# A change to a kernel

A Trainium2 kernel in raw Bass. Each change is traced through the code before it is run; then its result is given, and at the end why.

## The inputs

From the reference program:

~~~python
kernel_name = 'mk_metaformer_d4_conv_nchw256_r4_7f0809'
~~~

The reference program's inputs, by name, type and shape:

~~~text
x: float32 [8, 64, 32, 32]
L0_conv_w_qkv: float32 [768, 64]
L0_conv_w_out: float32 [64, 256]
L0_conv_b_out: float32 [64]
L0_ffn_Wg: float32 [64, 8]
L0_ffn_bg: float32 [8]
L0_ffn_W1: float32 [8, 64, 256]
L0_ffn_b1: float32 [8, 256]
L0_ffn_W2: float32 [8, 256, 64]
L0_ffn_b2: float32 [8, 64]
L1_conv_W: float32 [64, 64]
L1_conv_b: float32 [64]
L1_ffn_gate_w: float32 [64, 8]
L1_ffn_gate_b: float32 [8]
L1_ffn_W1: float32 [8, 64, 128]
L1_ffn_b1: float32 [8, 128]
L1_ffn_W2: float32 [8, 128, 64]
L1_ffn_b2: float32 [8, 64]
L2_conv_ln_w: float32 [64]
L2_conv_ln_b: float32 [64]
L2_conv_skip_scale: float32 [1]
L2_conv_proj_w: float32 [64, 64]
L2_conv_proj_b: float32 [64]
L2_conv_W_in: float32 [8, 66]
L2_conv_conv_w: float32 [48, 1, 3]
L2_conv_conv_b: float32 [48]
L2_conv_dt_bias: float32 [2]
L2_conv_A_log: float32 [2]
L2_conv_D: float32 [2]
L2_conv_rms_w: float32 [16]
L2_conv_W_out: float32 [16, 8]
L2_ffn_Wg: float32 [64, 8]
L2_ffn_bg: float32 [8]
L2_ffn_W1: float32 [8, 64, 256]
L2_ffn_b1: float32 [8, 256]
L2_ffn_W2: float32 [8, 256, 64]
L2_ffn_b2: float32 [8, 64]
L3_conv_w_reduce: float32 [64, 64]
L3_conv_w_span: float32 [9, 64]
L3_conv_gamma: float32 [64]
L3_conv_beta: float32 [64]
L3_ffn_Wr: float32 [64, 8]
L3_ffn_br: float32 [8]
L3_ffn_ln_g: float32 [8, 64]
L3_ffn_ln_b: float32 [8, 64]
L3_ffn_W1: float32 [8, 64, 256]
L3_ffn_b1: float32 [8, 256]
L3_ffn_W2: float32 [8, 256, 64]
L3_ffn_b2: float32 [8, 64]
~~~

## The kernel

This version passes the check below. Parts that the changes do not touch are left out, as marked.

~~~python
from contextlib import ExitStack
import numpy as np
import concourse.bass as bass
# ... lines 4 to 9 stand in the diff
B, C, S = 8, 64, 1024
R = 2
P = R * C
Q = B // R
T = 512
NT = Q * S // T
E = 8
TOK = 128
NG = Q * S // TOK
JS = S // TOK
PARTS = 3
GW = PARTS * R * E
SPLIT, DM, DIN, DST, NH, HD = 8, 8, 16, 16, 2, 8
TAPS = 3
WIN3 = 9
# ... lines 25 to 30 stand in the diff
    sizes = [("ident", P), ("center", P), ("mean64", P), ("ones64", P), ("mean16", P),
             ("pairs", P), ("heads", P), ("rank", E), ("eps5", 1), ("eps6", 1), ("ones", P),
             ("l0_wkT", 256), ("l0_wvT", 256), ("l0_wq", 128), ("l0_woT", 128), ("l0_bo", 1),
             ("l1_wT", C), ("l1_b", C)]
    for name, blocks in HIDDEN.items():
        sizes += [(name + "_wg", R * E), (name + "_bg", E), (name + "_w1", E * blocks * 128),
                  (name + "_w2", E * blocks * C), (name + "_b1", E * blocks), (name + "_b2", E)]
    sizes += [("m_lnw", 1), ("m_lnb", 1), ("m_win", 4 * P), ("m_cw", TAPS * 3),
              ("m_cb", 3), ("m_wdt", Q * P), ("m_dtb", 1), ("m_alog", 1), ("m_d", 1),
              ("m_rms", 1), ("m_wout", C), ("m_skip", 1), ("m_proj", P), ("m_projb", 1),
              ("i_wr", P), ("i_ws", WIN3 * P), ("i_gamma", 1), ("i_beta", 1),
              ("l3_g", E), ("l3_b", E)]
    at, out = 0, {}
# ... lines 44 to 48 left out
class Count:
    def __init__(self, sem):
        self.sem, self.base = sem, 0
    def at(self, n):
        return n + self.base
class Chain:
    def __init__(self, eng, count, start=0):
        self.eng, self.count, self.start, self.n = eng, count, start, 0
    def step(self, ins):
        self.n += 1
        ins.then_inc(self.count.sem, 1)
        self.eng.wait_ge(self.count.sem, self.count.at(self.start + self.n))
def build(nc, x_dram, w_dram, sel_dram, out_dram, stages):
    ctx = ExitStack()
    with ctx:
# ... lines 64 to 66 left out
        def count(name):
            counts.append(Count(ctx.enter_context(nc.semaphore(name))))
            return counts[-1]
        X = sb("X", [P, Q * S])
        XN = sb("XN", [P, Q * S])
        W = sb("W", [P, NCOLS])
        SEL = sb("SEL", [P, E, P], BF16)
        IDB = sb("IDB", [P, P], BF16)
        ARENA = sb("ARENA", [P, 23600])
        ROWS = sb("ROWS", [P, 2 * S + 2 * P])
        scratch = [nc.dram_tensor(f"scratch_{k}", (B, P, S), FP32, kind="Internal").ap() for k in "zxbc"]
        ys_dram = nc.dram_tensor("scratch_y", (B, P, S), FP32, kind="Internal").ap()
        PS = ctx.enter_context(nc.psum_tensor("PS", [P, 8, T], FP32))
        def w(name, lo=0, hi=None, rows=slice(None)):
            at, n = COLS[name]
            return W[rows, at + lo:at + (n if hi is None else hi)]
        def apart(eng):
            eng.wait_ge(loaded.sem, CREDIT + 64)
        def half(r):
            return slice(r * C, (r + 1) * C)
        class Arena:
            def __init__(self):
                self.used = 0
            def take(self, *shape):
# ... lines 91 to 93 left out
                assert self.used <= 23600, self.used
                if len(shape) == 2:
                    ap = ap.rearrange("p (a b) -> p a b", b=shape[1])
                if len(shape) == 3:
                    ap = ap.rearrange("p (a b c) -> p a b c", b=shape[1], c=shape[2])
                return ap
        loaded = count("loaded")
        stored = count("stored")
        ln_centered = count("ln_centered")
        ln_squared = count("ln_squared")
        ln_varied = count("ln_varied")
        ln_log = count("ln_log")
# ... lines 106 to 119 stand in the diff
        e_wcopy = count("e_wcopy")
        e_out = count("e_out")
        e_scaled = count("e_scaled")
        e_added = count("e_added")
        e_fold = count("e_fold")
        a_b1 = count("a_b1")
        a_b1copy = count("a_b1copy")
        a_ctx = count("a_ctx")
        a_ctxcopy = count("a_ctxcopy")
# ... lines 129 to 201 left out
        with nc.Block() as block:
            @block.sync
            def _(sp):
                xv = x_dram.rearrange("(q r) c s -> (r c) q s", r=R)
                for r in range(R):
                    src = x_dram.rearrange("(q r) c s -> r c q s", r=R)[r]
                    sp.dma_start(X[half(r), :].rearrange("c (q s) -> c q s", q=Q), src).then_inc(loaded.sem, 16)
                sp.dma_start(W[:, :], w_dram).then_inc(loaded.sem, 16)
                sp.dma_start(SEL[:, :, :], sel_dram).then_inc(loaded.sem, 16)
                sp.wait_ge(loaded.sem, CREDIT + 64)
            @block.gpsimd
            def _(pool):
                for c in counts:
                    pool.sem_inc(c.sem, CREDIT)
# ... lines 216 to 218 left out
        with nc.Block() as block:
            @block.vector
            def _(dve):
                nc.vector.tensor_copy(IDB[:, :], w("ident")).then_inc(stored.sem, 1)
                dve.wait_ge(stored.sem, stored.at(1))
        def tile(buf, t):
            return buf[:, bass.ds(t * T, T)]
        def layer_norm(dst, src, eps, affine=None):
            a = Arena()
            SQ, LOG, INV, NRM = a.take(2, T), a.take(2, T), a.take(2, T), a.take(2, T)
            with nc.Block() as block:
                @block.tensor
                def _(pe):
                    with pe.Fori(0, NT // 2) as i:
                        for k in range(2):
                            pe.wait_ge(ln_normed.sem, ln_normed.at(i * 2 + (k - 1)))
                            nc.tensor.matmul(PS[:, k, :], w("center"), tile(src, i * 2 + k),
                                             start=True, stop=True).then_inc(ln_centered.sem, 1)
                        for k in range(2):
                            pe.wait_ge(ln_squared.sem, ln_squared.at(i * 2 + (k + 1)))
                            nc.tensor.matmul(PS[:, 2 + k, :], w("mean64"), SQ[:, k, :],
                                             start=True, stop=True).then_inc(ln_varied.sem, 1)
                @block.scalar
                def _(act):
                    act.preload_act_table_set(LN_EXP)
                    with act.Fori(0, NT // 2) as i:
                        for k in range(2):
                            act.wait_ge(ln_centered.sem, ln_centered.at(i * 2 + (k + 1)))
                            nc.scalar.activation(SQ[:, k, :], PS[:, k, :], ACT.Square)\
                                .then_inc(ln_squared.sem, 1)
                        for k in range(2):
                            act.wait_ge(ln_varied.sem, ln_varied.at(i * 2 + (k + 1)))
# ... lines 251 to 257 left out
                def _(dve):
                    with dve.Fori(0, NT // 2) as i:
                        for k in range(2):
                            dve.wait_ge(ln_inverted.sem, ln_inverted.at(i * 2 + (k + 1)))
                            if affine is None:
                                nc.vector.tensor_tensor(tile(dst, i * 2 + k), PS[:, k, :], INV[:, k, :],
                                                        ALU.mult).then_inc(ln_normed.sem, 1)
                            else:
                                nc.vector.tensor_tensor(NRM[:, k, :], PS[:, k, :], INV[:, k, :],
                                                        ALU.mult).then_inc(ln_scaled.sem, 1)
                                dve.wait_ge(ln_scaled.sem, ln_scaled.at(i * 2 + (k + 1)))
                                nc.vector.tensor_scalar(tile(dst, i * 2 + k), NRM[:, k, :], w(affine[0]),
                                                        w(affine[1]), ALU.mult, ALU.add)\
                                    .then_inc(ln_normed.sem, 1)
            for c in (ln_centered, ln_squared, ln_varied, ln_log, ln_inverted, ln_normed):
# ... lines 273 to 460 stand in the diff
            NM, SUM, GT, CT = a.take(2 * R), a.take(2 * R), a.take(2 * P), a.take(2 * R, P)
            B1S, MT = a.take(2 * R, C), a.take(C)
            NU = 2 * R
            def wide(bank, n=2):
                return PS[:, bank:bank + n, :].rearrange("p a b -> p (a b)")
            with nc.Block() as block:
                @block.sync
                def _(sp):
                    with sp.Fori(0, Q) as q:
                        sp.wait_ge(a_out.sem, a_out.at(q * 2))
                        sp.dma_start(XS, XN[:, bass.ds(q * S, S)]).then_inc(a_input.sem, 16)
                @block.tensor
                def _(pe):
                    mm = nc.tensor.matmul
                    with pe.Fori(0, Q) as q:
# ... lines 476 to 482 left out
                        def turn(u):
                            pe.wait_ge(a_exp.sem, a_exp.at(q * NU + (u + 1)))
                            pe.wait_ge(a_pt.sem, a_pt.at(q * NU + u))
                            for j in range(JS):
                                last = nc.tensor.transpose(PS[:, 4 + j // 4, (j % 4) * TOK:(j % 4 + 1) * TOK],
                                                           PC[:, u % 2, j * TOK:(j + 1) * TOK], w("ident"))
                            last.then_inc(a_turned.sem, 1)
# ... lines 490 to 536 left out
                def _(act):
                    act.preload_act_table_set(LN_EXP)
                    with act.Fori(0, Q) as q:
                        for u in range(NU):
# ... lines 541 to 544 left out
                            nc.scalar.activation(PC[:, u % 2, :], wide(2 * (u % 2)), ACT.Exp,
                                                 bias=NM[:, u:u + 1], accum_out=SUM[:, u:u + 1])\
# ... lines 547 to 552 left out
                def _(dve):
                    v = nc.vector
                    with dve.Fori(0, Q) as q:
# ... lines 556 to 559 left out
                        def keep(u):
                            r, b = divmod(u, 2)
                            dve.wait_ge(a_turned.sem, a_turned.at(q * NU + (u + 1)))
                            v.tensor_copy(PT[:, r, :, b * P:(b + 1) * P],
                                          wide(4).rearrange("p (j d) -> p j d", d=P)).then_inc(a_pt.sem, 1)
# ... lines 565 to 592 left out
        def similarity():
            a = Arena()
            XS, SQ, RN, XH = a.take(S), a.take(S), a.take(S), a.take(S)
            TT, RL, R2 = a.take(R, JS, C), a.take(R, S), a.take(R, S)
            with nc.Block() as block:
                @block.sync
                def _(sp):
                    with sp.Fori(0, Q) as q:
                        sp.wait_ge(s_mixed.sem, s_mixed.at(q * (JS * R)))
                        sp.dma_start(XS, XN[:, bass.ds(q * S, S)]).then_inc(s_input.sem, 16)
                @block.tensor
                def _(pe):
                    mm = nc.tensor.matmul
# ... lines 606 to 682 left out
        def mamba_project():
            a = Arena()
            XS, RAW, ACC, OUT = a.take(S), a.take(2, S + TAPS - 1), a.take(2, S), a.take(2, S)
# ... lines 686 to 689 left out
            with nc.Block() as block:
# ... lines 691 to 702 left out
                def _(pool):
                    nc.gpsimd.memset(RAW[:, :, 0:TAPS - 1], 0.0).then_inc(m_cleared.sem, 1)
                @block.tensor
                def _(pe):
                    mm = nc.tensor.matmul
# ... lines 708 to 721 left out
                def _(act):
# ... lines 723 to 734 left out
                    def silu(q, u):
                        r, k = UNITS[u]
                        act.wait_ge(m_stored[u % 2].sem, m_stored[u % 2].at((q * (NU // 2) + u // 2) * 16))
                        if k:
                            act.wait_ge(m_conv.sem, m_conv.at(q * NC + (r * 3 + k)))
                            f(OUT[:, u % 2, :], ACC[:, (r * 3 + k - 1) % 2, :], ACT.Silu,
                              bias=w("m_cb", k - 1, k)).then_inc(m_silu.sem, 1)
# ... lines 742 to 791 left out
        def mamba_scan():
            a = Arena()
            BT, CT = a.take(DST, TM), a.take(DST, TM)
# ... lines 795 to 800 left out
            for th in range(S // TM):
                now = slice(th * TM, (th + 1) * TM)
                with nc.Block() as block:
                    @block.sync
                    def _(sp):
                        for k, dst in ((2, BT), (3, CT)):
                            rows = scratch[k].rearrange("b (g n) s -> (b g) n s", n=DST)
# ... lines 808 to 838 left out
                    def _(dve):
                        v = nc.vector
                        dve.wait_ge(c_bc.sem, c_bc.at(4 * 16))
                        with dve.Fori(0, HD // 2) as i:
                            for k in range(2):
# ... lines 844 to 848 left out
                                def scan(n):
# ... lines 850 to 859 left out
                                def weigh(n):
                                    j = k * DST + n
                                    dve.wait_ge(c_scan.sem, c_scan.at(i * (2 * DST) + (j + 1)))
                                    dve.wait_ge(c_sum.sem, c_sum.at(i * (2 * DST) + max(j - 1, 0)))
                                    v.tensor_tensor(Z[:, j % 2, :], ST[:, j % 3, :], CT[:, n, :], ALU.mult)\
                                        .then_inc(c_z.sem, 1)
# ... lines 866 to 910 left out
        def mamba_gate():
            a = Arena()
            YL, XL, ZL, G, SQ, ROOT, YN = (a.take(R, S) for _ in range(7))
            WO = a.take(C)
            with nc.Block() as block:
                @block.sync
                def _(sp):
                    with sp.Fori(0, Q) as q:
                        for r in range(R):
                            sp.wait_ge(o_gated.sem, o_gated.at(q * R + r))
                            for src, dst in ((ys_dram, YL), (scratch[1], XL), (scratch[0], ZL)):
                                sp.dma_start(dst[:, r, :], src[bass.ds(q * R + r, 1), :, :]
                                             .rearrange("a p s -> (a p) s")).then_inc(o_input[r].sem, 16)
                @block.tensor
                def _(pe):
                    mm = nc.tensor.matmul
# ... lines 927 to 981 left out
                def _(pe):
                    with pe.Fori(0, NT // 2) as i:
                        for k in range(2):
                            t = i * 2 + k
                            pe.wait_ge(p_done.sem, p_done.at(t))
                            nc.tensor.matmul(PS[:, k, :], w("m_proj"), tile(XN, t), start=True, stop=True)\
                                .then_inc(p_out.sem, 1)
                @block.vector
                def _(dve):
                    with dve.Fori(0, NT // 2) as i:
                        for k in range(2):
                            t = i * 2 + k
                            dve.wait_ge(p_out.sem, p_out.at(t + 1))
                            nc.vector.scalar_tensor_tensor(tile(X, t), PS[:, k, :], w("m_projb"), tile(X, t),
                                                           ALU.add, ALU.add).then_inc(p_done.sem, 1)
        def involution():
            a = Arena()
            RR, RN = a.take(Q * S), a.take(Q * S)
            XP = a.take(PAD, PAD)
            TMP, SUM = a.take(2, T), a.take(2, T)
            TOTAL, NEGM, SS, SD, SCALE, SHIFT = (a.take(1) for _ in range(6))
            ROWS_T = T // IMG
            with nc.Block() as block:
                @block.tensor
                def _(pe):
                    mm = nc.tensor.matmul
# ... lines 1008 to 1014 left out
                def _(act):
# ... lines 1016 to 1022 left out
                    f(SD, PS[:, 0, 0:1], ACT.Sqrt, bias=w("eps5")).then_inc(b_total.sem, 1)
                    act.wait_ge(b_chain.sem, b_chain.at(5))
                    f(RN, RR, ACT.Relu, bias=SHIFT, scale=SCALE).then_inc(b_total.sem, 1)
# ... lines 1026 to 1037 left out
                def _(pool):
                    nc.gpsimd.memset(XP, 0.0).then_inc(b_cleared.sem, 1)
            with nc.Block() as block:
                @block.sync
                def _(sp):
                    with sp.Fori(0, Q) as q:
                        sp.wait_ge(i_scaled.sem, i_scaled.at(q * (2 * WIN3)))
                        sp.dma_start(XP[:, 1:1 + IMG, 1:1 + IMG],
                                     XN[:, bass.ds(q * S, S)].rearrange("p (a b) -> p a b", b=IMG))\
                            .then_inc(i_input.sem, 16)
# ... lines 1048 to 1087 left out
        def fold_gains():
            a = Arena()
            SHIFTED = a.take(E * 2)
            with nc.Block() as block:
                @block.tensor
                def _(pe):
                    for b in range(E * 2):
                        last = nc.tensor.matmul(PS[:, 0, b:b + 1], w("L3_w1", b * 128, (b + 1) * 128, slice(0, C)),
                                                w("l3_b", b // 2, b // 2 + 1, slice(0, C)), start=True, stop=True)
                    last.then_inc(f_shift.sem, 1)
                @block.vector
                def _(dve):
                    v = nc.vector
                    dve.wait_ge(f_shift.sem, f_shift.at(1))
                    v.tensor_tensor(w("L3_b1"), w("L3_b1"), PS[:, 0, 0:E * 2], ALU.add).then_inc(f_done.sem, 1)
                    for e in range(E):
                        v.tensor_scalar(w("L3_w1", e * 256, (e + 1) * 256), w("L3_w1", e * 256, (e + 1) * 256),
                                        w("l3_g", e, e + 1), None, ALU.mult).then_inc(f_done.sem, 1)
        for s in stages:
            if s == "ln6":
# ... lines 1108 to 1117 stand in the diff
                {"L0": linear_attention, "L1": similarity, "project": mamba_project, "scan": mamba_scan,
                 "mgate": mamba_gate, "mout": mamba_output, "L3": involution, "fold": fold_gains}[s]()
        with nc.Block() as block:
            @block.sync
            def _(sp):
                src = stages and stages[-1].startswith("ln") and XN or X
                for r in range(R):
                    dst = out_dram.rearrange("(q r) c s -> r c q s", r=R)[r]
# ... lines 1126 to 1132 stand in the diff
    W = _np.zeros((P, NCOLS), _np.float32)
    def put(name, a, rows=slice(None)):
        at, n = COLS[name]
        W[rows, at:at + n] = a.reshape(a.shape[0], n)
    p = _np.arange(P)
    eye = _np.eye(P, dtype=_np.float32)
    same = (p[:, None] // C == p[None, :] // C).astype(_np.float32)
    put("ident", eye)
    put("center", eye - same / C)
    put("mean64", same / C)
    put("ones64", same)
    put("mean16", (p[:, None] // DIN == p[None, :] // DIN).astype(_np.float32) / DIN)
    put("pairs", (p[:, None] % C == p[None, :] % C).astype(_np.float32) / (B * S))
    put("heads", (p[:, None] // 32 == p[None, :] // 32).astype(_np.float32))
    put("rank", _np.tile(_np.arange(E, 0, -1, dtype=_np.float32), (P, 1)))
# ... lines 1148 to 1166 left out
    for name, blocks in HIDDEN.items():
        g = {k: f[f"{name}_ffn_{k}"] for k in gates[name] + ("W1", "b1", "W2", "b2")}
        put(name + "_wg", diagonal(g[gates[name][0]], R))
        put(name + "_bg", _np.tile(g[gates[name][1]], (P, 1)))
# ... lines 1171 to 1203 left out
def selectors():
    import numpy as _np
    sel = _np.zeros((PARTS, R, E, E, R, C), _np.float32)
# ... lines 1207 to 1228 left out
~~~

## The check

Each version is built for the chip and then run in the instruction-level simulator with its race detector on. The run must end, and the outputs must be finite and agree with the reference within bounds. A version can fail by a data race, a semaphore race, a deadlock, NaN or inf, wrong values, a read of memory that it has not written, or a refusal by the build. The simulator fills memory that was never written with NaN and refuses most reads of bytes that still belong to an earlier tile. The race detector takes semaphore waits and drains, with what follows from them, as order. Queue order serves between TensorE's matmuls and transposes, except in the row-tile case below; on another engine it does not order a compute instruction's write after an earlier compute instruction's read, whatever the distance. It also counts as data races, when nothing orders them, two engines on one PSUM bank and 32-partition quadrant, reads included; two matmuls from different row tiles of one tiling mode into one bank and quadrant; and two Pool instructions in which different Q7 cores both read or both write the same 16 partitions, the cores being counted from each operand's start partition. A wait on an engine's compute instruction covers its earlier compute instructions. Most reads of SBUF or PSUM bytes last written under another tensor's name are refused, padding included.

## Change 1, to the kernel above

~~~diff
--- before.py
+++ after.py
@@ -4,6 +4,7 @@
 from concourse import mybir
 FP32 = mybir.dt.float32
 BF16 = mybir.dt.bfloat16
+I32 = mybir.dt.int32
 ALU = mybir.AluOpType
 ACT = mybir.ActivationFunctionType
 AX = mybir.AxisListType
@@ -25,6 +26,7 @@
 IMG = 32
 PAD = IMG + 2
 LN_EXP = "natural_log_exp_and_others"
+RSQRT_MAGIC = 0x5F3759DF
 CREDIT = 2
 HIDDEN = {"L0": 2, "L1": 1, "L2": 2, "L3": 2}
 def columns():
@@ -106,14 +108,17 @@
         ln_scaled = count("ln_scaled")
         ln_inverted = count("ln_inverted")
         ln_normed = count("ln_normed")
+        ln_taken = count("ln_taken")
+        ln_newton = count("ln_newton")
         g_logits = count("g_logits")
-        g_exp = count("g_exp")
+        g_ranked = count("g_ranked")
+        g_bent = count("g_bent")
         g_cleared = count("g_cleared")
         g_chain = count("g_chain")
         g_split = count("g_split")
         g_turned = count("g_turned")
         g_rows = count("g_rows")
-        e_input = count("e_input")
+        e_input = [count(f"e_input{k}") for k in range(2)]
         e_hidden = count("e_hidden")
         e_gelu = count("e_gelu")
         e_weight = count("e_weight")
@@ -273,188 +278,325 @@
                 c.base += NT
             if affine:
                 ln_scaled.base += NT
-        WT = ROWS[:, 0:2 * S].bitcast(BF16)
-        def gate(layer, over_all):
+        WT = ROWS[:, 0:T].bitcast(BF16).rearrange("p (a b) -> p a b", b=T)
+        def experts(layer, over_all=False, norms=1):
+            blocks = HIDDEN[layer]
+            NB = E * blocks
+            NORMS = norms
+            renorm = norms == 2
+            G = T // TOK
+            GR = G * R
             a = Arena()
-            L, M, SC, S1, S2, EX = (a.take(NG * R, E) for _ in range(6))
-            M1, M2, W1, W2, D = (a.take(NG * R) for _ in range(5))
-            REST = a.take(NG * R, E)
-            PT = a.take(NG, GW // 2).rearrange("p a b -> p (a b)").bitcast(BF16)\
+            XS, H = a.take(2, T), a.take(2, R * T)
+            XE = a.take(2, T) if renorm else XS
+            WB, TMP, SUM = a.take(2, T), a.take(2, T), a.take(2, T)
+            SQ, CEN, VAR, INV, NEWT = (a.take(T) for _ in range(5))
+            L, M, SC, S1, S2, REST = (a.take(GR, E) for _ in range(6))
+            EX, EY = a.take(GR, E + 1), a.take(GR, E + 1)
+            M1, M2, W1, W2 = (a.take(GR) for _ in range(4))
+            D = EX[:, :, E:E + 1].rearrange("p a b -> p (a b)")
+            PT = a.take(G, GW // 2).rearrange("p a b -> p (a b)").bitcast(BF16)\
                 .rearrange("p (g k r e) -> p g k r e", k=PARTS, r=R, e=E)
             PTW = PT.rearrange("p g k r e -> p g (k r e)")
+            NEWTON = 2 + 3 * 3
+            RANK, WEIGH = 12 + (2 if over_all else 1), 8 + (6 if over_all else 2)
+            SIDE = 7
+            if renorm:
+                pe_at = {0: "center", 3: "vary", 6: "logits", 9: "center2", 11: "vary2", 15: "turn"}
+                act_at = {1: "square", 9: "bend", 10: "square2", 15: "rows"}
+                dve_at = {-1: "keep", 1: "start 3 3", 2: "3 norm", 3: "rank", 4: "keep2 weigh",
+                          5: "start2 3 3", 6: "3 norm2"}
+            elif norms == 1:
+                pe_at = {0: "center", 3: "vary", 8: "logits", 14: "turn"}
+                act_at = {1: "square", 11: "bend", 14: "rows"}
+                dve_at = {-1: "keep", 1: "start 3 3", 2: "3 norm", 4: "rank", 6: "weigh"}
+            else:
+                pe_at = {1: "logits", 7: "turn"}
+                act_at = {4: "bend", 7: "rows"}
+                dve_at = {1: "rank", 4: "weigh"}
             def over(m):
-                return m.unsqueeze(2).to_broadcast([P, NG * R, E])
+                return m.unsqueeze(2).to_broadcast([P, GR, E])
             def gr(v):
                 return v.rearrange("p (g r) e -> p g r e", r=R)
             with nc.Block() as block:
+                if not norms:
+                    @block.sync
+                    def _(sp):
+                        for k in range(2):
+                            sp.dma_start(XS[:, k, :], tile(XN, k)).then_inc(e_input[k].sem, 16)
+                        with sp.Fori(0, NT // 2 - 1) as i:
+                            for k in range(2):
+                                sp.wait_ge(e_hidden.sem, e_hidden.at((i * 2 + k + 1) * NB))
+                                sp.dma_start(XS[:, k, :], tile(XN, i * 2 + k + 2))\
+                                    .then_inc(e_input[k].sem, 16)
+                @block.gpsimd
+                def _(pool):
+                    nc.gpsimd.memset(ROWS[:, 0:T], 0.0).then_inc(g_cleared.sem, 1)
+                    def tile_of(t, k):
+                        for e in range(1, E):
+                            pool.wait_ge(e_scaled.sem, e_scaled.at(t * E + (e + 1)))
+                            if e > 1:
+                                pool.wait_ge(e_added.sem, e_added.at(t * (E - 1) + (e - 1)))
+                            nc.gpsimd.tensor_tensor(SUM[:, k, :], SUM[:, k, :], TMP[:, e % 2, :], ALU.add)\
+                                .then_inc(e_added.sem, 1)
+                    with pool.Fori(0, NT // 2) as i:
+                        for k in range(2):
+                            tile_of(i * 2 + k, k)
                 @block.tensor
                 def _(pe):
-                    for g in range(NG):
-                        last = nc.tensor.matmul(PS[:, 0, g * R * E:(g + 1) * R * E],
-                                                XN[:, g * TOK:(g + 1) * TOK], w(layer + "_wg"),
-                                                start=True, stop=True)
-                    last.then_inc(g_logits.sem, 1)
-                    pe.wait_ge(g_split.sem, g_split.at(1))
-                    for t in range(NT):
-                        if t >= 2:
-                            pe.wait_ge(g_rows.sem, g_rows.at(t - 1))
-                        bank = PS[0:GW, 2 + t % 2, 0:T // 2].bitcast(BF16)
-                        for j in range(T // TOK):
-                            last = nc.tensor.transpose(bank[:, j * TOK:(j + 1) * TOK],
-                                                       PTW[:, t * (T // TOK) + j, :], IDB[:, :])
+                    mm = nc.tensor.matmul
+                    def center(p, k, n):
+                        if n:
+                            pe.wait_ge(g_ranked.sem, g_ranked.at(p + 1))
+                        else:
+                            pe.wait_ge(g_rows.sem, g_rows.at(p))
+                        mm(PS[:, SIDE, :], w("center"), XS[:, k, :] if n else tile(X, p),
+                           start=True, stop=True).then_inc(ln_centered.sem, 1)
+                    def vary(p, k, n):
+                        pe.wait_ge(ln_squared.sem, ln_squared.at(p * NORMS + (n + 1)))
+                        mm(PS[:, SIDE, :], w("mean64"), SQ, start=True, stop=True).then_inc(ln_varied.sem, 1)
+                    def logits(p, k, turn=None):
+                        if norms:
+                            pe.wait_ge(ln_normed.sem, ln_normed.at(p * NORMS + 1))
+                        else:
+                            pe.wait_ge(e_input[k].sem, e_input[k].at((turn + 1) * 16))
+                            pe.wait_ge(g_rows.sem, g_rows.at(p))
+                        for g in range(G):
+                            last = mm(PS[:, SIDE, g * R * E:(g + 1) * R * E], XS[:, k, g * TOK:(g + 1) * TOK],
+                                      w(layer + "_wg"), start=True, stop=True)
+                        last.then_inc(g_logits.sem, 1)
+                    def transpose(p, k):
+                        if renorm:
+                            pe.wait_ge(ln_taken.sem, ln_taken.at((p + 1) * (2 * NORMS)))
+                        pe.wait_ge(g_split.sem, g_split.at(p + 1))
+                        for g in range(G):
+                            last = mm(PS[0:GW, SIDE, g * TOK:(g + 1) * TOK], PTW[:, g, :], IDB[:, :],
+                                      start=True, stop=True)
                         last.then_inc(g_turned.sem, 1)
+                    def prepare(what, p, k, turn):
+                        if what == "center":
+                            center(p, k, 0)
+                        elif what == "vary":
+                            vary(p, k, 0)
+                        elif what == "logits":
+                            logits(p, k, turn)
+                        elif what == "center2":
+                            center(p, k, 1)
+                        elif what == "vary2":
+                            vary(p, k, 1)
+                        elif what == "turn":
+                            transpose(p, k)
+                    def tile_of(t, k, i, more=True):
+                        if norms:
+                            pe.wait_ge(ln_normed.sem, ln_normed.at((t + 1) * NORMS))
+                        def up(b):
+                            pe.wait_ge(e_gelu.sem, e_gelu.at(t * NB + (b - 1)))
+                            for r in range(R):
+                                last = mm(PS[:, (b % 2) * R + r, :], w(layer + "_w1", b * 128, (b + 1) * 128, half(r)),
+                                          XE[half(r), k, :], start=True, stop=True)
+                            last.then_inc(e_hidden.sem, 1)
+                        def down(b):
+                            e, part = divmod(b, blocks)
+                            if part == 0:
+                                pe.wait_ge(e_wcopy.sem, e_wcopy.at(t * E + e))
+                                if e == 0:
+                                    pe.wait_ge(g_rows.sem, g_rows.at(t + 1))
+                                mm(PS[:, 6, :], SEL[:, e, :], WT[:, k, :], start=True, stop=True)\
+                                    .then_inc(e_weight.sem, 1)
+                                pe.wait_ge(e_scaled.sem, e_scaled.at(t * E + (e - 1)))
+                            pe.wait_ge(e_gelu.sem, e_gelu.at(t * NB + (b + 1)))
+                            for r in range(R):
+                                last = mm(PS[half(r), 4 + e % 2, :], w(layer + "_w2", b * C, (b + 1) * C),
+                                          H[:, b % 2, r * T:(r + 1) * T], start=part == 0, stop=part == blocks - 1)
+                            if part == blocks - 1:
+                                last.then_inc(e_out.sem, 1)
+                        up(0)
+                        for b in range(NB):
+                            if b + 1 < NB:
+                                up(b + 1)
+                            down(b)
+                            if more:
+                                prepare(pe_at.get(b), t + 1, 1 - k, i + k)
+                    for b in sorted(pe_at):
+                        prepare(pe_at[b], 0, 0, 0)
+                    with pe.Fori(0, NT // 2 - 1) as i:
+                        for k in range(2):
+                            tile_of(i * 2 + k, k, i)
+                    tile_of(NT - 2, 0, NT // 2 - 1)
+                    tile_of(NT - 1, 1, NT // 2 - 1, more=False)
                 @block.scalar
                 def _(act):
-                    act.preload_act_table_set(LN_EXP)
-                    act.wait_ge(g_exp.sem, g_exp.at(1))
-                    if over_all:
-                        nc.scalar.activation(EX, EX, ACT.Exp).then_inc(g_exp.sem, 1)
-                    nc.scalar.activation(D, D, ACT.Exp).then_inc(g_exp.sem, 1)
-                    act.wait_ge(g_cleared.sem, g_cleared.at(1))
-                    for t in range(NT):
-                        act.wait_ge(g_turned.sem, g_turned.at(t + 1))
-                        nc.scalar.copy(WT[0:GW, t * T:(t + 1) * T],
-                                       PS[0:GW, 2 + t % 2, 0:T // 2].bitcast(BF16)).then_inc(g_rows.sem, 1)
-                @block.gpsimd
-                def _(pool):
-                    nc.gpsimd.memset(ROWS[:, 0:2 * S], 0.0).then_inc(g_cleared.sem, 1)
+                    f = nc.scalar.activation
+                    act.preload_act_table(ACT.Gelu)
+                    def square(p, n):
+                        act.wait_ge(ln_taken.sem, ln_taken.at(p * (2 * NORMS) + (2 * n + 1)))
+                        f(SQ, CEN, ACT.Square).then_inc(ln_squared.sem, 1)
+                    def bend(p):
+                        act.wait_ge(g_ranked.sem, g_ranked.at(p + 1))
+                        if over_all:
+                            f(EX, EX, ACT.Tanh, scale=0.5).then_inc(g_bent.sem, 1)
+                        else:
+                            f(D, D, ACT.Tanh, scale=0.5).then_inc(g_bent.sem, 1)
+                    def rows(p, k):
+                        act.wait_ge(g_cleared.sem, g_cleared.at(1))
+                        act.wait_ge(g_turned.sem, g_turned.at(p + 1))
+                        nc.scalar.copy(WT[0:GW, k, :], PS[0:GW, SIDE, :])\
+                            .then_inc(g_rows.sem, 1)
+                    def prepare(what, p, k):
+                        if what == "square":
+                            square(p, 0)
+                        elif what == "bend":
+                            bend(p)
+                        elif what == "square2":
+                            square(p, 1)
+                        elif what == "rows":
+                            rows(p, k)
+                    def tile_of(t, k, more=True):
+                        def weight(e):
+                            act.wait_ge(e_weight.sem, e_weight.at(t * E + (e + 1)))
+                            act.wait_ge(e_scaled.sem, e_scaled.at(t * E + (e - 1)))
+                            nc.scalar.copy(WB[:, e % 2, :], PS[:, 6, :]).then_inc(e_wcopy.sem, 1)
+                        for b in range(NB + 1):
+                            if b < NB:
+                                act.wait_ge(e_hidden.sem, e_hidden.at(t * NB + (b + 1)))
+                                f(H[:, b % 2, :], PS[:, (b % 2) * R:(b % 2) * R + R, :].rearrange("p a b -> p (a b)"),
+                                  ACT.Gelu, bias=w(layer + "_b1", b, b + 1)).then_inc(e_gelu.sem, 1)
+                            if b and (b - 1) % blocks == 0:
+                                weight((b - 1) // blocks)
+                            if b and more:
+                                prepare(act_at.get(b - 1), t + 1, 1 - k)
+                    for b in sorted(act_at):
+                        prepare(act_at[b], 0, 0)
+                    with act.Fori(0, NT // 2 - 1) as i:
+                        for k in range(2):
+                            tile_of(i * 2 + k, k)
+                    tile_of(NT - 2, 0)
+                    tile_of(NT - 1, 1, more=False)
                 @block.vector
                 def _(dve):
                     v = nc.vector
-                    step = Chain(dve, g_chain).step
-                    rank = w("rank").unsqueeze(1).to_broadcast([P, NG * R, E])
-                    dve.wait_ge(g_logits.sem, g_logits.at(1))
-                    step(v.tensor_tensor(L, PS[:, 0, :].rearrange("p (a e) -> p a e", e=E),
-                                         w(layer + "_bg").unsqueeze(1).to_broadcast([P, NG * R, E]), ALU.add))
-                    for src, m, sel in ((L, M1, S1), (M, M2, S2)):
-                        step(v.tensor_reduce(m, src, AX.X, ALU.max))
-                        step(v.tensor_tensor(SC, src, over(m), ALU.is_equal))
-                        step(v.tensor_tensor(SC, SC, rank, ALU.mult))
-                        step(v.tensor_reduce(W1, SC, AX.X, ALU.max))
-                        step(v.tensor_tensor(sel, SC, over(W1), ALU.is_equal))
-                        if sel is S1:
-                            step(v.scalar_tensor_tensor(M, S1, -3.0e38, L, ALU.mult, ALU.add))
-                    step(v.tensor_tensor(D, M2, M1, ALU.subtract))
-                    if over_all:
-                        step(v.tensor_tensor(EX, L, over(M1), ALU.subtract))
-                    v.tensor_copy(W2, M1).then_inc(g_exp.sem, 1)
-                    dve.wait_ge(g_exp.sem, g_exp.at(3 if over_all else 2))
-                    if over_all:
-                        step(v.tensor_reduce(M1, EX, AX.X, ALU.add))
-                    else:
-                        step(v.tensor_scalar(M1, D, 1.0, None, ALU.add))
-                    step(v.reciprocal(W1, M1))
-                    step(v.tensor_tensor(W2, D, W1, ALU.mult))
-                    step(v.tensor_tensor(S1, S1, over(W1), ALU.mult))
-                    step(v.tensor_tensor(S2, S2, over(W2), ALU.mult))
-                    step(v.tensor_tensor(L, S1, S2, ALU.add))
-                    rest = L
-                    for k in range(PARTS):
-                        step(v.tensor_copy(PT[:, :, k, :, :], gr(rest)))
-                        if k < PARTS - 1:
-                            step(v.tensor_tensor(gr(REST), gr(rest), PT[:, :, k, :, :], ALU.subtract))
-                            rest = REST
-                    v.tensor_copy(M2, M1).then_inc(g_split.sem, 1)
-                    gate.steps = 1 + 5 + 1 + 5 + 1 + (2 if over_all else 1) + 5 + 5
-            g_logits.base += 1
-            g_exp.base += 3 if over_all else 2
-            g_chain.base += gate.steps
-            g_split.base += 1
-            g_cleared.base += 1
-            g_turned.base += NT
-            g_rows.base += NT
-        def experts(layer):
-            blocks = HIDDEN[layer]
-            NB = E * blocks
-            a = Arena()
-            XS, H = a.take(2, T), a.take(2, R * T)
-            WB, TMP, SUM = a.take(2, T), a.take(2, T), a.take(2, T)
-            with nc.Block() as block:
-                @block.sync
-                def _(sp):
-                    with sp.Fori(0, NT // 2) as i:
+                    rank_of = w("rank").unsqueeze(1).to_broadcast([P, GR, E])
+                    def keep(p, n):
+                        dve.wait_ge(ln_centered.sem, ln_centered.at(p * NORMS + (n + 1)))
+                        v.tensor_copy(CEN, PS[:, SIDE, :]).then_inc(ln_taken.sem, 1)
+                    def invert(p, k, n, chain, what):
+                        step = chain.step
+                        if what.startswith("start"):
+                            dve.wait_ge(ln_varied.sem, ln_varied.at(p * NORMS + (n + 1)))
+                            v.tensor_scalar(VAR, PS[:, SIDE, :], w("eps5"), None, ALU.add).then_inc(ln_taken.sem, 1)
+                            dve.wait_ge(ln_taken.sem, ln_taken.at(p * (2 * NORMS) + 2 * (n + 1)))
+                            step(v.tensor_scalar(INV.bitcast(I32), VAR.bitcast(I32), 1, None,
+                                                 ALU.arith_shift_right))
+                            step(v.tensor_scalar(INV.bitcast(I32), INV.bitcast(I32), -1, RSQRT_MAGIC,
+                                                 ALU.mult, ALU.add))
+                        elif what == "3":
+                            step(v.tensor_tensor(NEWT, INV, INV, ALU.mult))
+                            step(v.scalar_tensor_tensor(NEWT, NEWT, -0.5, VAR, ALU.mult, ALU.mult))
+                            step(v.scalar_tensor_tensor(INV, NEWT, 1.5, INV, ALU.add, ALU.mult))
+                        else:
+                            assert chain.n == NEWTON
+                            v.tensor_tensor((XE if n else XS)[:, k, :], CEN, INV, ALU.mult)\
+                                .then_inc(ln_normed.sem, 1)
+                    def rank(p):
+                        step = Chain(dve, g_chain, p * (RANK + WEIGH)).step
+                        dve.wait_ge(g_logits.sem, g_logits.at(p + 1))
+                        step(v.tensor_tensor(L, PS[:, SIDE, 0:GR * E].rearrange("p (a e) -> p a e", e=E),
+                                             w(layer + "_bg").unsqueeze(1).to_broadcast([P, GR, E]), ALU.add))
+                        for src, m, sel in ((L, M1, S1), (M, M2, S2)):
+                            step(v.tensor_reduce(m, src, AX.X, ALU.max))
+                            step(v.tensor_tensor(SC, src, over(m), ALU.is_equal))
+                            step(v.tensor_tensor(SC, SC, rank_of, ALU.mult))
+                            step(v.tensor_reduce(W1, SC, AX.X, ALU.max))
+                            step(v.tensor_tensor(sel, SC, over(W1), ALU.is_equal))
+                            if sel is S1:
+                                step(v.scalar_tensor_tensor(M, S1, -3.0e38, L, ALU.mult, ALU.add))
+                        if over_all:
+                            step(v.tensor_tensor(EX[:, :, 0:E], L, over(M1), ALU.subtract))
+                        step(v.tensor_tensor(D, M2, M1, ALU.subtract))
+                        assert step.__self__.n == RANK
+                        dve.sem_inc(g_ranked.sem, 1)
+                    def weigh(p):
+                        step = Chain(dve, g_chain, p * (RANK + WEIGH) + RANK).step
+                        dve.wait_ge(g_bent.sem, g_bent.at(p + 1))
+                        if over_all:
+                            step(v.tensor_scalar(EY, EX, -1.0, 1.0, ALU.mult, ALU.add))
+                            step(v.reciprocal(EY, EY))
+                            step(v.scalar_tensor_tensor(EX, EX, 1.0, EY, ALU.add, ALU.mult))
+                            step(v.tensor_reduce(M1, EX[:, :, 0:E], AX.X, ALU.add))
+                            step(v.reciprocal(W1, M1))
+                            step(v.tensor_tensor(W2, D, W1, ALU.mult))
+                        else:
+                            step(v.tensor_scalar(W1, D, -0.5, 0.5, ALU.mult, ALU.add))
+                            step(v.tensor_scalar(W2, D, 0.5, 0.5, ALU.mult, ALU.add))
+                        step(v.tensor_tensor(S1, S1, over(W1), ALU.mult))
+                        step(v.tensor_tensor(S2, S2, over(W2), ALU.mult))
+                        step(v.tensor_tensor(L, S1, S2, ALU.add))
+                        rest = L
+                        for part in range(PARTS):
+                            step(v.tensor_copy(PT[:, :, part, :, :], gr(rest)))
+                            if part < PARTS - 1:
+                                step(v.tensor_tensor(gr(REST), gr(rest), PT[:, :, part, :, :], ALU.subtract))
+                                rest = REST
+                        assert step.__self__.n == WEIGH
+                        dve.sem_inc(g_split.sem, 1)
+                    def prepare_all(p, k):
+                        chains = [Chain(dve, ln_newton, p * (NORMS * NEWTON) + n * NEWTON) for n in range(NORMS)]
+                        norm = [0]
+                        def run(steps):
+                            for what in steps.split():
+                                if what in ("keep", "keep2"):
+                                    keep(p, int(what == "keep2"))
+                                elif what == "rank":
+                                    rank(p)
+                                elif what == "weigh":
+                                    weigh(p)
+                                else:
+                                    invert(p, k, norm[0], chains[norm[0]], what)
+                                    if what == "norm":
+                                        norm[0] = NORMS - 1
+                        return run
+                    def tile_of(t, k, more=True):
+                        prepare = prepare_all(t + 1, 1 - k)
+                        if more:
+                            prepare(dve_at.get(-1, ""))
+                        for e in range(E):
+                            dve.wait_ge(e_wcopy.sem, e_wcopy.at(t * E + (e + 1)))
+                            dve.wait_ge(e_out.sem, e_out.at(t * E + (e + 1)))
+                            if e:
+                                dve.wait_ge(e_added.sem, e_added.at(t * (E - 1) + max(e - 2, 0)))
+                            v.scalar_tensor_tensor(
+                                TMP[:, e % 2, :] if e else SUM[:, k, :], PS[:, 4 + e % 2, :],
+                                w(layer + "_b2", e, e + 1), WB[:, e % 2, :],
+                                ALU.add, ALU.mult).then_inc(e_scaled.sem, 1)
+                            if more:
+                                prepare(dve_at.get(e, ""))
+                        dve.wait_ge(e_added.sem, e_added.at((t + 1) * (E - 1)))
+                        v.tensor_tensor(tile(X, t), tile(X, t), SUM[:, k, :], ALU.add).then_inc(e_fold.sem, 1)
+                    prepare = prepare_all(0, 0)
+                    for e in sorted(dve_at):
+                        prepare(dve_at[e])
+                    with dve.Fori(0, NT // 2 - 1) as i:
                         for k in range(2):
-                            sp.wait_ge(e_hidden.sem, e_hidden.at((i * 2 + k) * NB))
-                            sp.dma_start(XS[:, k, :], tile(XN, i * 2 + k)).then_inc(e_input.sem, 16)
-                @block.tensor
-                def _(pe):
-                    with pe.Fori(0, NT // 2) as i:
-                        for k in range(2):
-                            t = i * 2 + k
-                            pe.wait_ge(e_input.sem, e_input.at((t + 1) * 16))
-                            def up(b):
-                                pe.wait_ge(e_gelu.sem, e_gelu.at(t * NB + (b - 1)))
-                                for r in range(R):
-                                    last = nc.tensor.matmul(
-                                        PS[:, (b % 2) * R + r, :], w(layer + "_w1", b * 128, (b + 1) * 128, half(r)),
-                                        XS[half(r), k, :], start=True, stop=True)
-                                last.then_inc(e_hidden.sem, 1)
-                            def down(b):
-                                e, part = divmod(b, blocks)
-                                if part == 0:
-                                    pe.wait_ge(e_wcopy.sem, e_wcopy.at(t * E + e))
-                                    nc.tensor.matmul(PS[:, 6, :], SEL[:, e, :], WT[:, bass.ds(t * T, T)],
-                                                     start=True, stop=True).then_inc(e_weight.sem, 1)
-                                    pe.wait_ge(e_scaled.sem, e_scaled.at(t * E + (e - 1)))
-                                pe.wait_ge(e_gelu.sem, e_gelu.at(t * NB + (b + 1)))
-                                for r in range(R):
-                                    last = nc.tensor.matmul(
-                                        PS[half(r), 4 + e % 2, :], w(layer + "_w2", b * C, (b + 1) * C),
-                                        H[:, b % 2, r * T:(r + 1) * T], start=part == 0, stop=part == blocks - 1)
-                                if part == blocks - 1:
-                                    last.then_inc(e_out.sem, 1)
-                            up(0)
-                            for b in range(1, NB):
-                                up(b)
-                                down(b - 1)
-                            down(NB - 1)
-                @block.scalar
-                def _(act):
-                    with act.Fori(0, NT // 2) as i:
-                        for k in range(2):
-                            t = i * 2 + k
-                            for b in range(NB):
-                                act.wait_ge(e_hidden.sem, e_hidden.at(t * NB + (b + 1)))
-                                nc.scalar.activation(
-                                    H[:, b % 2, :], PS[:, (b % 2) * R:(b % 2) * R + R, :].rearrange("p a b -> p (a b)"),
-                                    ACT.Gelu, bias=w(layer + "_b1", b, b + 1)).then_inc(e_gelu.sem, 1)
-                @block.vector
-                def _(dve):
-                    with dve.Fori(0, NT // 2) as i:
-                        for k in range(2):
-                            t = i * 2 + k
-                            for e in range(E):
-                                dve.wait_ge(e_weight.sem, e_weight.at(t * E + (e + 1)))
-                                nc.vector.tensor_copy(WB[:, e % 2, :], PS[:, 6, :]).then_inc(e_wcopy.sem, 1)
-                                dve.wait_ge(e_wcopy.sem, e_wcopy.at(t * E + (e + 1)))
-                                dve.wait_ge(e_out.sem, e_out.at(t * E + (e + 1)))
-                                if e:
-                                    dve.wait_ge(e_added.sem, e_added.at(t * (E - 1) + max(e - 2, 0)))
-                                nc.vector.scalar_tensor_tensor(
-                                    TMP[:, e % 2, :] if e else SUM[:, k, :], PS[:, 4 + e % 2, :],
-                                    w(layer + "_b2", e, e + 1), WB[:, e % 2, :],
-                                    ALU.add, ALU.mult).then_inc(e_scaled.sem, 1)
-                            dve.wait_ge(e_added.sem, e_added.at((t + 1) * (E - 1)))
-                            nc.vector.tensor_tensor(tile(X, t), tile(X, t), SUM[:, k, :], ALU.add)\
-                                .then_inc(e_fold.sem, 1)
-                @block.gpsimd
-                def _(pool):
-                    with pool.Fori(0, NT // 2) as i:
-                        for k in range(2):
-                            t = i * 2 + k
-                            for e in range(1, E):
-                                pool.wait_ge(e_scaled.sem, e_scaled.at(t * E + (e + 1)))
-                                if e > 1:
-                                    pool.wait_ge(e_added.sem, e_added.at(t * (E - 1) + (e - 1)))
-                                nc.gpsimd.tensor_tensor(SUM[:, k, :], SUM[:, k, :], TMP[:, e % 2, :], ALU.add)\
-                                    .then_inc(e_added.sem, 1)
-            e_input.base += NT * 16
+                            tile_of(i * 2 + k, k)
+                    tile_of(NT - 2, 0)
+                    tile_of(NT - 1, 1, more=False)
+            if not norms:
+                for c in e_input:
+                    c.base += NT // 2 * 16
             e_hidden.base += NT * NB
             e_gelu.base += NT * NB
             for c in (e_weight, e_wcopy, e_out, e_scaled):
                 c.base += NT * E
             e_added.base += NT * (E - 1)
             e_fold.base += NT
+            for c in (ln_centered, ln_squared, ln_varied, ln_normed):
+                c.base += NT * NORMS
+            ln_taken.base += NT * NORMS * 2
+            ln_newton.base += NT * NORMS * NEWTON
+            for c in (g_logits, g_ranked, g_bent, g_split, g_turned, g_rows):
+                c.base += NT
+            g_chain.base += NT * (RANK + WEIGH)
+            g_cleared.base += 1
         def linear_attention():
             a = Arena()
             XS, PC, PT, XT = a.take(S), a.take(2, S), a.take(R, JS, 2 * P), a.take(JS, R, C)
@@ -1108,10 +1250,8 @@
                 layer_norm(XN, X, "eps6")
             elif s == "ln5":
                 layer_norm(XN, X, "eps5")
-            elif s.startswith("gate"):
-                gate(s[4:6], over_all=s[4:6] == "L1")
             elif s.startswith("exp"):
-                experts(s[3:5])
+                experts(s[3:5], over_all=s[3:5] == "L1", norms={"L1": 0, "L3": 2}.get(s[3:5], 1))
             elif s == "ln5affine":
                 layer_norm(XN, XN, "eps5", ("m_lnw", "m_lnb"))
             else:
@@ -1126,7 +1266,7 @@
                     sp.dma_start(dst, src[half(r), :].rearrange("c (q s) -> c q s", q=Q))\
                         .then_inc(loaded.sem, 16)
                 sp.wait_ge(loaded.sem, loaded.at(32))
-STAGES = ["ln6","L0","ln5","gateL0","expL0","ln6","L1","ln5","gateL1","expL1","ln6","ln5affine","project","scan","mgate","ln5affine","mout","ln5","gateL2","expL2","ln6","L3","fold","ln5","gateL3","expL3"]
+STAGES = ["ln6","L0","expL0","ln6","L1","ln5","expL1","ln6","ln5affine","project","scan","mgate","ln5affine","mout","expL2","ln6","L3","fold","expL3"]
 def packed(inputs):
     import numpy as _np
     f = {k: _np.asarray(v) for k, v in inputs.items()}
~~~

### Trace

1. Hunks in order.
 - I32 and RSQRT_MAGIC are added.
 - Semaphores ln_taken, ln_newton, g_ranked and g_bent are added, g_exp goes, and e_input becomes a list of two.
 - gate and experts merge into one block. WT shrinks to two slots in ROWS[:, 0:T]. Bank 7 (SIDE) carries center, variance, logits and turned weights. The WB copy moves to ScalarE. Layer norm runs inside with a Newton inverse root.
 - The dispatch and STAGES drop gate stages and some ln5 stages.

2. Constants: NT = 4·1024/512 = 8, G = 4, GR = 8, GW = 48, NB = 16 (8 for L1). Arena words with renorm: 1024+2048+1024+3072+2560+384+144+32+96 = 10384, far under 23600.

3. Chain counts. rank makes 1+6+5 = 12 steps, plus D (and EX for L1), so 13 or 14, matching RANK. weigh makes 2+3+5 = 10 or 6+3+5 = 14, matching WEIGH. "start 3 3" plus "3" is 2+6+3 = 11 = NEWTON. The asserts hold, and the base additions equal the increments per tile times NT.

4. Bank 7, norms=1, preparation p.
 - center waits `g_rows.at(p)`, so ScalarE has finished copying p-1.
 - keep reads after ln_centered. vary waits ln_squared, which follows `ln_taken.at(p*2+1)`, so keep is done.
 - start reads after ln_varied. logits waits ln_normed, which is later on VectorE than the VAR read that was itself waited for.
 - rank reads after g_logits. The turn waits g_split, after every rank step. rows reads after g_turned.
 No two engines meet on the bank.

5. Renorm adds center2, which waits `g_ranked.at(p + 1)`, hence after L was read. vary2 follows keep2 through square2. The turn waits `ln_taken.at((p + 1) * 4)`, so start2's read is over. L1 has logits waiting g_rows(p), then the turn after g_split. Each handover has its own wait.

6. g_ranked and g_split are raised by `dve.sem_inc`, a sequencer action. Does that run ahead of the datapath? The Trainium skill's PSUM page warns that such an increment does not mean completion. Here every preceding step goes through Chain, whose `wait_ge` holds the sequencer until that step completed, so the increment comes after completion.

7. Write after read on VectorE's own buffers needs more than queue order.
 - CEN: keep(p) waits ln_centered(p). TensorE had waited ln_normed for the previous norm in logits, or at the start of tile_of for norm2. ScalarE's read in square was waited for by vary.
 - INV: the first step follows ln_varied, issued by TensorE after the same ln_normed waits.
 - VAR and NEWT readers are Chain steps, already waited for.
 - PT: weigh(p) follows g_bent, g_ranked and g_logits(p), the last issued after transpose(p-1). The matmul completes after it, since TensorE matmuls complete in order.
 - SUM: STT e=0 of t+2 waits e_out, whose matmul waited e_scaled at (t+2)·8-1. That covers the fold of tile t.

8. XS and XE slot 1-k are rewritten during tile t after e_out of t. TensorE finished t-1's ups, logits and second center before those. SQ is overwritten only after a later center completes, hence after the earlier vary read it. H[b%2] is rewritten after e_hidden for up(b), issued after down(b-2). WB slot e%2 waits `e_scaled.at(t * E + (e - 1))`: STT e-2 is done, and at e=0 the previous tile's STT 6. Bank 6 is rewritten only after e_wcopy t·8+e.

9. WT: pool clears ROWS[:, 0:T]. ScalarE waits g_cleared before its first copy, and TensorE waits `g_rows.at(t + 1)` before SEL. Rows 48 to 127 are therefore zero. 512 fp32 words give 1024 bf16, two slots of 512. Slot 1-k is overwritten after g_turned, later on TensorE than tile t-1's reads.

10. Deadlock, norms=1, tile t.
 - TensorE b=0: up(1), down(0), center. VectorE's initial keep is satisfied.
 - ScalarE's square comes after gelu(2), which needs up(2) at b=1. vary at b=3 follows.
 - VectorE after e=1 starts Newton and after e=2 writes norm, needing out(2) at b=5. logits is at b=8.
 - rank after e=4 needs out(4) at b=9. ScalarE's bend comes after gelu(12), before which down(9) can finish.
 - weigh after e=6 needs out(6) at b=13 and weight(6), issued by ScalarE in iteration 13. The turn at b=14 has both. rows comes in ScalarE iteration 15 after weight(7), whose e_weight came from down(14).
 No wait points forward.

11. Renorm: rank after e=3 allows center2 at b=9 and bend in ScalarE iteration 10. keep2 allows square2 in iteration 11, before which weight(5) needs down(10) and STT 4, both free. vary2 at b=11 feeds start2 after e=5, and norm2 precedes the next tile. L1: rank after e=1 uses logits at b=1; bend in iteration 5 precedes weigh after e=4; the turn is at b=7, rows in iteration 8. The prologue lists for p=0 interleave in the same causal order. All proceed.

12. L1 input. Slot 0's first load is awaited with (0+1)·16. At t=2i the next slot is 1 with turn i; at t=2i+1 it is slot 0 with turn i+1; at t=6 it is slot 1 with turn 3, i.e. 64. Each slot gets 1+3 loads, so 64 matches the base. The overwrite waits `e_hidden.at((i * 2 + k + 1) * NB)`, the tile's last up; logits for that tile ran earlier.

13. Numbers. The shift works on raw bits. The mult-add passes through fp32, losing about 64 units of the seed's bit pattern, harmless for a seed within a few percent; three Newton steps square the error to fp32 level. Is the update right? (1.5 - 0.5·VAR·INV²)·INV is. Tanh form: W1 = 0.5-0.5·tanh(D/2), W2 = 0.5+0.5·tanh(D/2), the two-way softmax. For L1, (1+tanh)/(1-tanh) = exp; L - M1 ≤ 0 keeps the denominator at 1 or more. No division by zero.

14. L3's second norm renormalises data already at unit variance, shifting it by about eps/2, and fold's gains still apply. L0 and L2 take eps5 from X, as the dropped stages did.

15. Legality. The turn is bf16 by bf16 into fp32 PSUM [48,128]. The up pair uses different row tiles in different banks. VectorE has one PSUM tensor per instruction, and Pool touches none. The preload names Gelu, not Tanh, but the Trainium skill says the back end inserts loads. Whether `EX[:, :, E:E+1]` merges its unit dim, and whether the int immediates are accepted, depends on builder lines not printed. No printed line refuses them.

16. Forecast: no fault is met. The riskiest new access is bank 7's reuse, closed at the wrap by `pe.wait_ge(g_rows.sem, g_rows.at(p))`. The remaining risk is a build refusal, or integer handling of the seed.

Verdict before the run: it passes the check (chance of passing: 80 in 100).

### Result

The version passed the check.

## Why change 1 passed

A near version failed with a semaphore race:

~~~text
SemaphoreRace: PE (I-888) waits for semaphore $119 e_input >= 18, which can be met by SP (I-730) (incremented it to 18) and also by SP (I-731) (incremented it to 34): on hardware the wait may pass after either.
~~~

From that version to this one (the hunks that bear on the fault; 2 others are left out):

~~~diff
--- before.py
+++ after.py
@@ -119,5 +119,5 @@
         g_turned = count("g_turned")
         g_rows = count("g_rows")
-        e_input = count("e_input")
+        e_input = [count(f"e_input{k}") for k in range(2)]
         e_hidden = count("e_hidden")
         e_gelu = count("e_gelu")
@@ -324,9 +324,10 @@
                     def _(sp):
                         for k in range(2):
-                            sp.dma_start(XS[:, k, :], tile(XN, k)).then_inc(e_input.sem, 16)
+                            sp.dma_start(XS[:, k, :], tile(XN, k)).then_inc(e_input[k].sem, 16)
                         with sp.Fori(0, NT // 2 - 1) as i:
                             for k in range(2):
                                 sp.wait_ge(e_hidden.sem, e_hidden.at((i * 2 + k + 1) * NB))
-                                sp.dma_start(XS[:, k, :], tile(XN, i * 2 + k + 2)).then_inc(e_input.sem, 16)
+                                sp.dma_start(XS[:, k, :], tile(XN, i * 2 + k + 2))\
+                                    .then_inc(e_input[k].sem, 16)
                 @block.gpsimd
                 def _(pool):
@@ -355,9 +356,9 @@
                         pe.wait_ge(ln_squared.sem, ln_squared.at(p * NORMS + (n + 1)))
                         mm(PS[:, SIDE, :], w("mean64"), SQ, start=True, stop=True).then_inc(ln_varied.sem, 1)
-                    def logits(p, k):
+                    def logits(p, k, turn=None):
                         if norms:
                             pe.wait_ge(ln_normed.sem, ln_normed.at(p * NORMS + 1))
                         else:
-                            pe.wait_ge(e_input.sem, e_input.at((p + 1) * 16))
+                            pe.wait_ge(e_input[k].sem, e_input[k].at((turn + 1) * 16))
                             pe.wait_ge(g_rows.sem, g_rows.at(p))
                         for g in range(G):
@@ -373,5 +374,5 @@
                                       start=True, stop=True)
                         last.then_inc(g_turned.sem, 1)
-                    def prepare(what, p, k):
+                    def prepare(what, p, k, turn):
                         if what == "center":
                             center(p, k, 0)
@@ -379,5 +380,5 @@
                             vary(p, k, 0)
                         elif what == "logits":
-                            logits(p, k)
+                            logits(p, k, turn)
                         elif what == "center2":
                             center(p, k, 1)
@@ -385,6 +386,6 @@
                             vary(p, k, 1)
                         elif what == "turn":
-                            turn(p, k)
-                    def tile_of(t, k, more=True):
+                            transpose(p, k)
+                    def tile_of(t, k, i, more=True):
                         if norms:
                             pe.wait_ge(ln_normed.sem, ln_normed.at((t + 1) * NORMS))
@@ -416,12 +417,12 @@
                             down(b)
                             if more:
-                                prepare(pe_at.get(b), t + 1, 1 - k)
+                                prepare(pe_at.get(b), t + 1, 1 - k, i + k)
                     for b in sorted(pe_at):
-                        prepare(pe_at[b], 0, 0)
+                        prepare(pe_at[b], 0, 0, 0)
                     with pe.Fori(0, NT // 2 - 1) as i:
                         for k in range(2):
-                            tile_of(i * 2 + k, k)
-                    tile_of(NT - 2, 0)
-                    tile_of(NT - 1, 1, more=False)
+                            tile_of(i * 2 + k, k, i)
+                    tile_of(NT - 2, 0, NT // 2 - 1)
+                    tile_of(NT - 1, 1, NT // 2 - 1, more=False)
                 @block.scalar
                 def _(act):
@@ -581,5 +582,6 @@
                     tile_of(NT - 1, 1, more=False)
             if not norms:
-                e_input.base += NT * 16
+                for c in e_input:
+                    c.base += NT // 2 * 16
             e_hidden.base += NT * NB
             e_gelu.base += NT * NB
~~~

The easiest place to break is L1's input prefetch. With `norms` 0, SP issues two loads back to back, `for k in range(2): sp.dma_start(XS[:, k, :], ...)`, so both slots are in flight at once.

The near version raised one `e_input` for both. Its message shows the wait for 18 could be met by I-730 (to 18) or by I-731 (to 34). That wait is likely the prologue's `logits(0, 0)`, where 18 is 16 plus the credit of 2. The Trainium skill's DMA page states the rule: a DMA's 16 increments come from engines that finish independently, so with two DMAs on one semaphore the second's increments can fill the first's count. It asks for one semaphore per in-flight slot.

This version does that with `e_input = [count(f"e_input{k}") for k in range(2)]`, `.then_inc(e_input[k].sem, 16)` and `e_input[k].at((turn + 1) * 16)`. Within a slot, the next load waits `e_hidden.at((i * 2 + k + 1) * NB)`. TensorE reaches that count only after the `logits` wait on the previous load, so each semaphore has one load in flight. Four loads per slot give 64, matching `c.base += NT // 2 * 16`.

The kernel before the change shared one `e_input` safely: its `sp.wait_ge(e_hidden.sem, e_hidden.at((i * 2 + k) * NB))` issued each load only after the previous tile's last `up`.

The trace in hindsight. The forecast was right. Step 12 decided it for the input loads: its counts (turns, 1+3 loads, 64) recount correctly. It did not state why the split was needed, namely two loads in flight on one count, and step 16 named bank 7 as the riskiest access instead.

Step 11 is false in "weight(5) needs down(10) and STT 4": `e_scaled.at(t * E + (e - 1))` at e=5 asks for count 8t+4, met by the STT of e=3. The deadlock argument survives.

Step 15 left the `EX[:, :, E:E + 1]` view and the integer immediates open, on builder lines not printed; the simulator run settles that the build and the checker accept them, and that step 13's seed is accurate enough there. Chip behaviour was not run.

To carry over. When a change prefetches into two slots so that two DMAs are in flight together, check that each slot has its own semaphore, unless every wait counts both DMAs, and that a slot's next load is issued only after the wait on its previous load has passed or after that load has completed.
